# Shared-expert schedule: steps 4–6 moved ahead of the routed-tile loop, partial sums split into five parts over PSUM banks, late combines and gathers re-paced

A Trainium2 kernel in raw Bass, reviewed for correctness before it was run.

## The reference

~~~python
import numpy as np
import jax
import jax.numpy as jnp
def _softmax(x, axis=-1):
    return jax.nn.softmax(x, axis=axis)
def _gelu(x):
    return jax.nn.gelu(x, approximate=True)
def _silu(x):
    return jax.nn.silu(x)
def _sigmoid(x):
    return jax.nn.sigmoid(x)
def _layernorm(x, axis=-1, eps=1e-05):
    m = jnp.mean(x, axis=axis, keepdims=True)
    v = jnp.var(x, axis=axis, keepdims=True)
    return (x - m) / jnp.sqrt(v + eps)
def _scatter_add(tgt, idx, src, axis=0):
    return tgt.at[idx].add(src)
def _segment_sum(src, seg, n):
    return jax.ops.segment_sum(src, seg, n)
kernel_name = 'mk_adaln_d1_jaxref_r8_88c12a'
def setup_inputs(seed: int=0):
    np.random.seed(seed)
    _w = jnp.asarray
    def _L0_attn_setup():
        import math
        import jax, jax.numpy as jnp
        import numpy as np
        B, T, D = (2, 256, 256)
        NH, NKV = (32, 8)
        HD = D // NH
        key = jax.random.key(seed)
        kx, kq, kk, kv, ko = jax.random.split(key, 5)
        s = 1.0 / math.sqrt(D)
        return {'x': jax.random.normal(kx, (B, T, D), dtype=jnp.float32), 'wq': jax.random.normal(kq, (D, NH * HD), dtype=jnp.float32) * s, 'wk': jax.random.normal(kk, (D, NKV * HD), dtype=jnp.float32) * s, 'wv': jax.random.normal(kv, (D, NKV * HD), dtype=jnp.float32) * s, 'wo': jax.random.normal(ko, (NH * HD, D), dtype=jnp.float32) * s}
    _L0_attn_in = _L0_attn_setup()
    def _L0_ffn_setup():
        import jax, jax.numpy as jnp
        import numpy as np
        TOP_K = 4
        key = jax.random.key(seed)
        ks = jax.random.split(key, 8)
        B, S, D, E, H, HS = (2, 256, 256, 16, 128, 512)
        scaled = lambda k, shape, fan: jax.random.normal(k, shape, jnp.float32) * fan ** (-0.5)
        return {'x': jax.random.normal(ks[0], (B, S, D), jnp.float32), 'w_router': scaled(ks[1], (D, E), D), 'we1': scaled(ks[2], (E, D, H), D), 'we3': scaled(ks[3], (E, D, H), D), 'we2': scaled(ks[4], (E, H, D), H), 'ws1': scaled(ks[5], (D, HS), D), 'ws3': scaled(ks[6], (D, HS), D), 'ws2': scaled(ks[7], (HS, D), HS)}
    _L0_ffn_in = _L0_ffn_setup()
    _L0_c = _w((lambda *s: np.random.randn(*s).astype(np.float32) * 0.05)(2, 256))
    _L0_wmod = _w((lambda *s: np.random.randn(*s).astype(np.float32) * 0.05)(256, 6 * 256) * 256 ** (-0.5))
    _d = {'L0_attn_x': _L0_attn_in['x'], 'L0_attn_wq': _L0_attn_in['wq'], 'L0_attn_wk': _L0_attn_in['wk'], 'L0_attn_wv': _L0_attn_in['wv'], 'L0_attn_wo': _L0_attn_in['wo'], 'L0_ffn_w_router': _L0_ffn_in['w_router'], 'L0_ffn_we1': _L0_ffn_in['we1'], 'L0_ffn_we3': _L0_ffn_in['we3'], 'L0_ffn_we2': _L0_ffn_in['we2'], 'L0_ffn_ws1': _L0_ffn_in['ws1'], 'L0_ffn_ws3': _L0_ffn_in['ws3'], 'L0_ffn_ws2': _L0_ffn_in['ws2'], 'L0_c': _L0_c, 'L0_wmod': _L0_wmod}
    _x0 = _d['L0_attn_x']
    _d['L0_attn_x'] = jax.random.normal(jax.random.fold_in(jax.random.key(seed), 1), (2, 1024, 256), dtype=_x0.dtype)
    del _x0
    return _d
def reference(L0_attn_x, L0_attn_wq, L0_attn_wk, L0_attn_wv, L0_attn_wo, L0_ffn_w_router, L0_ffn_we1, L0_ffn_we3, L0_ffn_we2, L0_ffn_ws1, L0_ffn_ws3, L0_ffn_ws2, L0_c, L0_wmod):
    def _L0_attn_ref(x, wq, wk, wv, wo):
        import math
        import jax, jax.numpy as jnp
        import numpy as np
        B, T, D = (2, 256, 256)
        NH, NKV = (32, 8)
        HD = D // NH
        bsz, seqlen, _ = x.shape
        q = (x @ wq).reshape(bsz, seqlen, NH, HD).transpose(0, 2, 1, 3)
        k = (x @ wk).reshape(bsz, seqlen, NKV, HD).transpose(0, 2, 1, 3)
        v = (x @ wv).reshape(bsz, seqlen, NKV, HD).transpose(0, 2, 1, 3)
        rep = NH // NKV
        k = jnp.repeat(k, rep, axis=1)
        v = jnp.repeat(v, rep, axis=1)
        att = jnp.einsum('bhqd,bhkd->bhqk', q.astype(jnp.float32), k.astype(jnp.float32)) / math.sqrt(HD)
        mask = jnp.triu(jnp.ones((seqlen, seqlen), dtype=bool), k=1)
        att = jnp.where(mask[None, None, :, :], -jnp.inf, att)
        att = jax.nn.softmax(att, axis=-1)
        y = jnp.einsum('bhqk,bhkd->bhqd', att, v.astype(jnp.float32)).astype(q.dtype)
        y = y.transpose(0, 2, 1, 3).reshape(bsz, seqlen, NH * HD)
        return y @ wo
    def _L0_ffn_ref(x, w_router, we1, we3, we2, ws1, ws3, ws2):
        import jax, jax.numpy as jnp
        import numpy as np
        TOP_K = 4
        B, S, D = x.shape
        T = B * S
        E = w_router.shape[1]
        xt = x.reshape(T, D)
        probs = jax.nn.softmax(xt @ w_router, axis=-1)
        top_w, top_i = jax.lax.top_k(probs, TOP_K)
        top_w = top_w / jnp.sum(top_w, axis=-1, keepdims=True)
        cw = jnp.zeros((T, E), xt.dtype).at[jnp.arange(T)[:, None], top_i].add(top_w)
        g = jax.nn.silu(jnp.einsum('td,edh->teh', xt, we1)) * jnp.einsum('td,edh->teh', xt, we3)
        g = g * cw[:, :, None]
        moe_out = jnp.einsum('teh,ehd->td', g, we2)
        shared = jax.nn.silu(xt @ ws1) * (xt @ ws3) @ ws2
        k = TOP_K
        out = shared / (k + 1) + moe_out * (k / (k + 1))
        return out.reshape(B, S, D)
    x = L0_attn_x
    mod = (_silu(L0_c) @ L0_wmod).reshape(L0_c.shape[0], 6, 1, -1)
    sa, ca, ga, sb, cb, gb = (mod[:, 0], mod[:, 1], mod[:, 2], mod[:, 3], mod[:, 4], mod[:, 5])
    ga = (2 * (ga >= 0) - 1) * jnp.maximum(jnp.abs(ga), 0.25)
    gb = (2 * (gb >= 0) - 1) * jnp.maximum(jnp.abs(gb), 0.25)
    h = _layernorm(x, axis=-1) * (1 + ca) + sa
    x = x + ga * _L0_attn_ref(h, L0_attn_wq, L0_attn_wk, L0_attn_wv, L0_attn_wo)
    h = _layernorm(x, axis=-1) * (1 + cb) + sb
    x = x + gb * _L0_ffn_ref(h, L0_ffn_w_router, L0_ffn_we1, L0_ffn_we3, L0_ffn_we2, L0_ffn_ws1, L0_ffn_ws3, L0_ffn_ws2)
    return x
_drawn_inputs = setup_inputs
def setup_inputs(seed=0):
    import zlib
    import numpy as np
    out = dict(_drawn_inputs(seed))
    spreads = {}
    factors = {}
    for name, (base, spread) in spreads.items():
        noise = np.random.default_rng([zlib.crc32(name.encode()), seed]).standard_normal(out[name].shape)
        drawn = base * np.exp(spread * noise) if base else spread * noise
        out[name] = jnp.asarray(drawn.astype(out[name].dtype))
    for name, factor in factors.items():
        out[name] = (out[name] * factor).astype(out[name].dtype)
    return out
~~~

## The kernel before

This version passed the check below.

Parts that the change does not touch are left out, as marked.

~~~python
import math
from contextlib import ExitStack
import concourse.bass as bass
from concourse import mybir
F32 = mybir.dt.float32
F32R = mybir.dt.float32r
U32 = mybir.dt.uint32
ALU = mybir.AluOpType
ACT = mybir.ActivationFunctionType
AX = mybir.AxisListType
P = 128
B, T, D = 2, 1024, 256
NH, NKV, HD = 32, 8, 8
REP = NH // NKV
DC = D // P
TT = 512
TJ = TT // P
NT = B * T // P
NPASS = B * T // TT
GROUPS = B * NKV
TC = T // P
E, H, HS, TOPK = 16, 128, 512, 4
NS = HS // H
TILES = T * TOPK // P + E - 1
NTILE = B * TILES
ROUTES = TC * TOPK
WCOLS = DC * 2 * H + D
W13 = DC * 2 * H
EPS = 1e-5
SCALE = HD ** -0.5
LEAST = -3.0e38
PROD = 4 * HD
STACK = PROD + 2
SPAN, BEFORE, STEP, LATER = 4, 50, 33, 27
# ... lines 35 to 38 left out
STEPS = half_steps(0) + half_steps(1)
NSTEP = len(STEPS)
SCORE_SLOTS = sum(n for _, _, n in STEPS)
# ... lines 42 to 48 left out
WIDE = [(P, (0, 2), (0, 4, 2), 0, 0, True), (2 * P, (0, 2), (2, 3, 1), 0, 2, False),
# ... lines 50 to 54 left out
NARROW = [(hp, 1, 5) for hp in range(2)] + [(hp, 0, 7) for hp in range(2)] + \
    [(hp, hh, 6) for hh in range(2) for hp in range(2)] + [(hp, 1, 7) for hp in range(2)]
NPAIR = len(WIDE)
DIFFS = 3
DIFF_AT = {(1, 1): (2, 1), (6, 2): (0, 2), (8, 1): (1, 2)}
SLOT_ORDER = [(s, k) for s in range(NSTEP) for k in range(3 if (s, 2) in DIFF_AT else 2)]
DIFF_FREE = (0, 8 - NPAIR, 4)
FIRST_KY = 4
FIRST_IDLE = 8
SLOTS = 3
FIRST, AHEAD = 4, 5
NBUF = 3
LAG = 2
VB = 2 * (HD + 1)
# ... lines 69 to 76 left out
def block_kernel(nc, x_in, wq_in, wk_in, wv_in, wo_in, wr_in, we1_in, we3_in, we2_in,
                 ws1_in, ws3_in, ws2_in, c_in, wmod_in, out):
    m_dram = nc.dram_tensor("max_rows", (GROUPS, 2, REP * TC, 4, 32), F32, kind="Internal").ap()
    y_dram = nc.dram_tensor("y_sums", (GROUPS, P, TT), F32, kind="Internal").ap()
    r_dram = nc.dram_tensor("row_reciprocals", (1, NH, T), F32, kind="Internal").ap()
# ... lines 82 to 84 left out
    with whole:
        def sb(stack, name, shape, dt):
            return stack.enter_context(nc.sbuf_tensor(name, shape, dt))
        def sem(name):
            return whole.enter_context(nc.semaphore(name))
        psum = whole.enter_context(nc.psum_tensor("psum", [P, 8, 512], F32))
# ... lines 91 to 109 left out
        xs = [nc.dram_tensor(f"x_sorted{b}", (TILES * P, D), F32, kind="Internal").ap() for b in range(B)]
        ys = [nc.dram_tensor(f"y_sorted{b}", (TILES * P, D), F32, kind="Internal").ap() for b in range(B)]
# ... lines 112 to 128 left out
        def variances(dve, link, b, sqrt_ready):
# ... lines 130 to 133 left out
            link(ins)
            dve.tensor_scalar(sd[:, tiles], mv[:, tiles, 1], EPS, None, ALU.add).then_inc(sqrt_ready, 1)
        def deviations(dve, link, b, sqrt_done):
            tiles = slice(b * TC, (b + 1) * TC)
            dve.wait_ge(sqrt_done, b + 1)
            link(dve.reciprocal(rstd[:, tiles], sd[:, tiles]))
        def square_roots(act, b, ready, done):
            tiles = slice(b * TC, (b + 1) * TC)
            act.wait_ge(ready, b + 1)
            act.activation(sd[:, tiles], sd[:, tiles], ACT.Sqrt).then_inc(done, 1)
        def normalise(dve, tile, xn):
            for j in range(TJ):
# ... lines 146 to 151 left out
        class Routing:
            def __init__(self, b, scratch):
                def part(at, *shape):
                    flat = scratch[:, at:at + math.prod(shape)]
                    if len(shape) == 1:
# ... lines 157 to 167 left out
                self.at, self.under, self.expert = part(1488, ROUTES), part(256, TILES, E), part(1408, TILES)
            def logits(self, dve, link, psum_logits):
                link(dve.tensor_reduce(out=self.lmax, in_=psum_logits, axis=AX.X, op=ALU.max))
                dve.tensor_tensor(out=self.lg, in0=psum_logits, in1=self.lmax.unsqueeze(2).to_broadcast([P, TC, E]),
# ... lines 172 to 199 left out
            def ranks(self, pe, to):
                hits = self.hits.rearrange("p j e -> p (j e)")
                pe.wait_ge(hits_s, self.b + 1)
                pe.matmul(to[:, 0:P], earlier, hits, start=True, stop=True)
                pe.matmul(to[:, P:2 * P], ones, hits, start=True, stop=True).then_inc(rank_full, 1)
            def totals(self, dve, link, psum_ranks, tiles):
                counts = psum_ranks[:, P:2 * P].rearrange("p (j e) -> p j e", e=E)
# ... lines 207 to 244 left out
        KX, KU, KD, KY = 0, T, T + TT, 2 * T
        KM, KROW = KY + TT, KY + T
# ... lines 247 to 257 left out
        q_dram = nc.dram_tensor("q_parts", (2, GROUPS, HD, 2, REP // 2, T), F32, kind="Internal").ap()
        k_dram = nc.dram_tensor("k_parts", (GROUPS * HD, 2, KROW), F32, kind="Internal").ap()
        K_OUT = [[(KY, 0, TT), (KX, 0, 3 * P), (KX + 3 * P, 0, P), (KU, 0, TT)],
                 [(KY + TT, 0, TT), (KX + TT, 0, 3 * P), (KX + TT + 3 * P, 0, P)]]
        PASS_OUT = [16 * (2 * DC + len(outs)) for outs in K_OUT]
# ... lines 263 to 304 left out
        FIRST_LOADS, LOADS, KEY_LOADS = 16 * 8, 16 * 10, 16 * 4
        MODCOLS = [1, 0, 4, 3]
        GATES = (2, 5)
        wmod_view = wmod_in.rearrange("(c p) n -> p c n", p=P)
        QKV = DC + 1
# ... lines 310 to 319 left out
        DIAG = [s for s, (half, blocks, _) in enumerate(STEPS) if blocks[0] >= half * (TC // 2)]
        NDIAG = len(DIAG)
        l_in, r_out, l_recip = sem("l_loaded"), sem("r_out"), sem("l_reciprocal")
        l32_in, r32_done, spread, pick_s = [sem(f"l32_loaded_{k}") for k in range(2)], sem("r32_done"), sem("r32_spread"), sem("pick_ready")
        y_in = [sem(f"y_loaded_{k}") for k in range(NPASS)]
        wo_done, yn_pool, yn_dve, att_full = sem("wo_gated_done"), sem("yn_by_pool"), sem("yn_by_dve"), sem("att_full")
        var2, sqrt2, xn2_done = sem("var2_ready"), sem("sqrt2_done"), sem("xn2_done")
        resid, xt2_full, xt2_read = sem("residual_done"), sem("xt2_full"), sem("xt2_read")
        h2_dve, h2_act, hi_dve, hi_act, h2_lo_s, h2_lo1_s = [sem(n) for n in (
            "h2_by_dve", "h2_by_act", "h2_high_by_dve", "h2_high_by_act", "h2_low_done", "h2_low1_done")]
        lg_full = sem("logits_full")
        lg_banks = 6, 5
        O_BANKS, LATE_BANKS, T_BANKS = (4, 5), (4, 6), ((4, 5), (4, 5), (4, 5), (6, 7))
        DOWN_BANKS = (2, 2, 4, 6)
        def up_bank(q):
            if q == 1 or q > 2 * NS + 1 and q % 2:
                return 2
            return 6 if q > NS and q % 2 else 0
        def used_before(q):
            return max([p for p in range(q) if up_bank(p) == up_bank(q)], default=-1)
        up1_full, up3_full, silu_done, mult_done = sem("up1_full"), sem("up3_full"), sem("silu_done"), sem("mult_done")
        def sums_in(eng, n):
            b, at = n // 2, n % 2 * (HD + 1)
            for m in range(DC):
                src = y_dram[b * NKV + 4 * m:b * NKV + 4 * m + 4].rearrange("g (h r) t -> g h r t", r=32)
# ... lines 345 to 381 left out
        def q_parts_out(eng, n, m):
# ... lines 383 to 385 left out
            for part in range(2):
                eng.dma_start(q_dram[m, gs, :, part, :, toks], q_parts[half][:, part, m, :].bitcast(F32)).then_inc(qk_out[n - 1], 16)
        def turned_x(pe, n):
            half = (n - 1) % 2
# ... lines 390 to 401 left out
        def router(pe, n):
# ... lines 403 to 410 left out
            for j in range(TJ):
                tile = (n - 1) * TJ + j
                for c in range(DC):
                    last = pe.matmul(to[:, tile % TC * E:(tile % TC + 1) * E], h2[:, half, c, j * P:(j + 1) * P], wr_sb[:, c, :],
                                     start=(c == 0), stop=(c == DC - 1))
            last.then_inc(lg_full, 1)
        sorted_s = [sem(f"x_sorted_{b}") for b in range(B)]
        AMONG = {8: (0,)}
        SCATTERED = 8
# ... lines 420 to 461 left out
        def up(pe, q):
            b, at, e = q // (2 * NS), q // NS % 2 * TT, q % NS
            for m, (freed, full) in enumerate(((silu_done, up1_full), (mult_done, up3_full))):
                if used_before(q) >= 0:
                    pe.wait_ge(freed, used_before(q) + 1)
                if q == 0 and m == 0:
                    pe.wait_ge(hi_dve, 2 * DC)
                    pe.wait_ge(h2_lo_s, 2)
                    pe.wait_ge(lo2, NS)
                n = 0
                for w, h in ((w_hi, h2_hi[b]), (w_lo, h2_hi[b]), (w_hi, h2_lo[b])):
                    for c in range(DC):
                        col = c * 2 * H + m * H
                        last = pe.matmul(bank[up_bank(q) + m][:], w[:, e, col:col + H], h[:, c, at:at + TT],
                                         start=(n == 0), stop=(n == 5))
                        n += 1
                last.then_inc(full, 1)
        def late_reciprocals(dve, half):
            dve.wait_ge(l32_in[half], 16)
# ... lines 481 to 490 left out
        OUT_GROUP, OUT_STEP = GROUPS - 3, 6
        OUT_AT = begun(OUT_GROUP, OUT_STEP)
        def pairs(group, s):
            return range(begun(group, s), begun(group, s + 1) if s + 1 < NSTEP else begun(group + 1, 0))
        with nc.Block() as block:
            @block.sync
            def _(sp):
                def x_load(q):
                    sp.dma_start(x_sb[:, q * TJ:(q + 1) * TJ, :], x_view[:, q * TJ:(q + 1) * TJ, :]).then_inc(x_s[q], 16)
                def wmod_load(first, n, loaded):
                    cols = slice(first * D, (first + n) * D)
                    sp.dma_start(wmod_sb[:, :, cols], wmod_view[:, :, cols]).then_inc(loaded, 16)
# ... lines 503 to 576 left out
                for group in range(GROUPS):
# ... lines 578 to 609 left out
                    elif group in (NKV + 3, NKV + 4):
                        n = group - NKV - 3
                        sp.wait_ge(r_out, 32)
                        sp.wait_ge(v_done, NPASS)
                        sums_in(sp, n)
                        recips_in(sp, n)
# ... lines 616 to 620 left out
            def _(pool):
                pool.memset(ident[:], 0.0).then_inc(ident_s, 1)
                pool.wait_ge(ident_s, 1)
                pool.affine_select(out=ident[:, :], in_=ident[:, :], compare_op=ALU.not_equal, fill=1.0, base=0,
# ... lines 625 to 696 left out
                for group in range(GROUPS):
                    for s, (half, blocks, _) in enumerate(STEPS):
# ... lines 699 to 731 left out
                        if s == 6 and group == NKV + 3:
                            pool.wait_ge(wor_s, 32)
                            pool.wait_ge(v_done, NPASS)
                            pool.wait_ge(gate_made, 1)
                            for b in range(B):
# ... lines 737 to 749 left out
                scatter(pool, 0, 6)
                pool.wait_ge(up1_full, 1)
                scatter(pool, 0, 7)
            @block.scalar
            def _(act):
                for b in range(B):
                    act.dma_start(c_sb[:, :, b], c_in[b, :].rearrange("(c p) -> p c", p=P),
                                  allow_slow_non_contiguous=True).then_inc(c_in_s, 16)
                act.wait_ge(c_in_s, 32)
                act.activation(c_sb[:], c_sb[:], ACT.Silu).then_inc(c_silu, 1)
                def q_marks(buf):
                    act.activation(qs[buf][:].rearrange("p h (n k) -> p (h n) k", k=P),
# ... lines 762 to 887 left out
            def _(pe):
# ... lines 889 to 1026 left out
                def narrow(n):
# ... lines 1028 to 1032 left out
                    pe.matmul(bank[narrow_bank][:], qs[buf][rows, hh, i * P:(i + 1) * P], km[buf][rows, KU:KU + TT],
                              start=True, stop=True).then_inc(narrow_full, 1)
                def released(group, s, slot):
                    before = SLOT_ORDER.index((s, slot)) - 2
# ... lines 1037 to 1044 left out
                    elif group + DIFF_AT[s, slot][1] < GROUPS:
                        which, ahead = DIFF_AT[s, slot]
                        pe.wait_ge(over_done, DIFFS * (group + ahead) + which + 1)
                def differences(group, which, first):
                    buf = group % NBUF
                    if which == 0:
# ... lines 1051 to 1121 left out
                for n in range(begun(0, 0)):
# ... lines 1123 to 1137 left out
                    if n == FIRST_IDLE:
                        pe.wait_ge(v_done, NPASS)
                    for _ in range(3 if n >= FIRST_IDLE else 0):
                        pe.matmul(bank[k_bank][:, 0:P], ident[:], ident[:], start=True, stop=True)
                pe.wait_ge(v_done, NPASS)
                for group in range(GROUPS):
                    for s in range(NSTEP):
# ... lines 1145 to 1169 left out
            def _(dve):
# ... lines 1171 to 1248 left out
                def wide(n):
                    w, (h0, h1), tiles, _, slot, _ = WIDE[n % NPAIR]
                    dve.wait_ge(wide_full, n + 1)
                    dve.tensor_reduce(out=max_parts[:, :, h0:h1, slice(*tiles), slot],
                                      in_=psum[:, wide_bank:wide_bank + 2, :].rearrange("p a (s w) -> p (a s) w", w=w),
                                      axis=AX.X, op=ALU.max).then_inc(wide_free, 1)
                def narrow(n):
                    group = n // NPAIR
# ... lines 1257 to 1259 left out
                    if i < TC - 2:
                        dve.tensor_reduce(out=to, in_=bank[narrow_bank][:], axis=AX.X, op=ALU.max).then_inc(narrow_free, 1)
                    elif i == TC - 2:
                        dve.wait_ge(over_done, DIFFS * group + 2)
                        m = 2 * hp + hh
                        scores = bank[narrow_bank].rearrange("p (a t) -> p a t", a=2)
                        dve.tensor_tensor_reduce(out=scores, in0=scores, in1=over6[:, m:REP + 1:REP - m, :], scale=1.0, scalar=LEAST,
                                                 op0=ALU.add, op1=ALU.max, accum_out=to).then_inc(narrow_free, 1)
                    else:
                        dve.wait_ge(over_done, DIFFS * group + 2 * hh + 1)
                        dve.tensor_tensor_reduce(out=bank[narrow_bank][:], in0=bank[narrow_bank][:], in1=over[:, hp, :], scale=1.0,
                                                 scalar=LEAST, op0=ALU.add, op1=ALU.max, accum_out=to).then_inc(narrow_free, 1)
                def negated(group):
                    dve.wait_ge(wide_free, NPAIR * (group + 1))
                    dve.wait_ge(narrow_free, NPAIR * (group + 1))
                    dve.tensor_reduce(out=neg_max[:], in_=max_parts[:].rearrange("p a h i s -> p (a h i) s"),
                                      axis=AX.X, op=ALU.max, negate=True).then_inc(neg_done, 1)
                    dve.wait_ge(neg_done, group + 1)
                    if group:
# ... lines 1279 to 1315 left out
                for n in (1, 2):
                    toks = slice((n - 1) * TT, n * TT)
                    dve.wait_ge(hi_dve, DC * n)
                    dve.tensor_tensor(out=h2_lo[0][:, :, toks], in0=h2[:, n - 1], in1=h2_hi[0][:, :, toks].bitcast(F32),
                                      op=ALU.subtract).then_inc(h2_lo_s, 1)
                dve.wait_ge(lg_full, 2)
                route[0].logits(dve, chain.link, bank[lg_banks[0]][:, 0:P].rearrange("p (j e) -> p j e", e=E))
                ranked = bank[lg_banks[0]][:, 2 * P:4 * P]
# ... lines 1324 to 1344 left out
        NX, NY, NG = 4, 4, 4
# ... lines 1346 to 1353 left out
            "g_high_done", "g_low_done", "down_done", "shared_read", "shared_added")]
        d4, d5 = sem("dve_chain4"), sem("dve_chain5")
        x_in_s = [sem(f"tile_loaded_{k}") for k in range(NX)]
        y_out_s = [sem(f"tile_out_{k}") for k in range(NY)]
        t_full, t_read, u_full, t_silu, t_mult, g_full, g_read, y_full, y_copied = [sem(n) for n in (
            "tile_turned", "tile_shifted", "tile_up", "tile_silu", "tile_mult", "tile_g_turned", "tile_g_read", "tile_down", "tile_y_copied")]
        rows_in_s, begun_s, combined, o_out = [sem(f"rows_gathered_{k}") for k in range(NG)], sem("combine_begun"), sem("combined"), sem("out_written")
        X_BANKS, U_BANKS, G_BANK, Y_BANKS = (0, 1), (2, 3), 4, (6, 7)
        AHEAD_T, STORE_LAG = 2, 8
        LATE_COMBINE = [7, 9, 10, 11, 13, 14, 15]
        RANK_AT, FIRST_COMBINE = 9, TILES + 11
        ROUTED_AT = RANK_AT + 7
        FRONT, STEPS_S = NS, NPASS * NS
        def stored(eng, tiles):
            for k in range(NY):
                eng.wait_ge(y_out_s[k], 16 * len(range(k, tiles, NY)))
        with nc.Block() as block:
            @block.sync
            def _(sp):
                for q in range(E // 4):
                    es = slice(4 * q, 4 * q + 4)
                    for w, src in enumerate((we1_in, we3_in)):
# ... lines 1376 to 1388 left out
                    sp.wait_ge(y_copied, k + 1)
                    sp.dma_start(ys[b][kk * P:(kk + 1) * P, :], yt[:, k % NY, :]).then_inc(y_out_s[k % NY], 16)
                for i in range(NTILE + STORE_LAG):
                    if i < NTILE:
                        load(i)
                    if i >= STORE_LAG:
                        store(i - STORE_LAG)
                for h in range(2 * NPASS):
                    tiles = slice(h * TJ // 2, (h + 1) * TJ // 2)
                    sp.wait_ge(shared_done, h + 1)
                    sp.wait_ge(combined, tiles.stop)
                    sp.dma_start(out_view[:, tiles, :], x_sb[:, tiles, :]).then_inc(o_out, 16)
                sp.wait_ge(o_out, 16 * 2 * NPASS)
            @block.gpsimd
            def _(pool):
                def gather(b):
                    stored(pool, (b + 1) * TILES)
                    if b == 0:
                        pool.wait_ge(sorted_s[1], 16 * ROUTES)
                    for j in range(TC):
                        n = b * TC + j
                        if n >= NG:
                            pool.wait_ge(combined, n - NG + 1)
                        for r in range(TOPK):
                            k = j * TOPK + r
                            if b == 0:
                                pool.wait_ge(u_full, TILES + STORE_LAG // 2 + k)
                            elif r == 0:
                                pool.wait_ge(up1_full, FRONT + 2 + j)
                            elif r == 2:
                                pool.wait_ge(down_done, FRONT + 1 + j)
                            pool.indirect_dma_start(out=rows[n % NG][:, r, :], out_offset=None, in_=ys[b],
                                                    in_offset=bass.IndirectOffsetOnAxis(ap=posi[:, b, k:k + 1], axis=0))\
                                .then_inc(rows_in_s[n % NG], 16)
                def scatters(*some):
                    for k in some:
                        scatter(pool, 0, k)
                scatters(8, 9)
                for m in range(DC):
                    pool.wait_ge(spread, DC + m + 1)
                    scatters(10 + 2 * m, 11 + 2 * m)
                pool.wait_ge(up1_full, 3)
                scatters(14, 15)
                pool.wait_ge(up3_full, 3)
                scatters(16, 17)
                pool.wait_ge(att_full, 6)
                scatters(18)
                pool.wait_ge(down_done, 1)
                scatters(19, 20)
                pool.wait_ge(down_done, 2)
                scatters(21)
                pool.wait_ge(up1_full, 4)
                scatters(22)
                pool.wait_ge(up3_full, 4)
                scatters(23)
                pool.wait_ge(down_done, 3)
                scatters(24, 25)
                for c in range(2 * DC):
                    pool.wait_ge(xt2_full, 2 * DC + c + 1)
                    scatters(26 + c)
                pool.wait_ge(up1_full, 5)
                scatters(30)
                pool.wait_ge(up3_full, 5)
# ... lines 1452 to 1459 left out
            def _(act):
                def high(q):
                    act.wait_ge(mult_done, q + 1)
                    if q >= 2:
                        act.wait_ge(down_done, q - 1)
                    act.activation(g_hi[q % 2], mid[:, q % 2, :], ACT.Copy).then_inc(ghi_done, 1)
                def shared_silu(q):
                    act.wait_ge(up1_full, q + 1)
                    if q >= 2:
                        act.wait_ge(glo_done, q - 1)
                    act.activation(mid[:, q % 2, :], bank[up_bank(q)][:], ACT.Silu).then_inc(silu_done, 1)
                def h2_of(n):
                    half = (n - 1) % 2
# ... lines 1473 to 1486 left out
                def silu(k):
                    act.wait_ge(u_full, k + 1)
                    if k >= 2:
                        act.wait_ge(g_full, k - 1)
                    act.activation(tm[:, k % 2, :], bank[U_BANKS[k % 2]][:, 0:P], ACT.Silu).then_inc(t_silu, 1)
                def combine_begin(n):
                    b, j = n // TC, n % TC
                    act.wait_ge(rows_in_s[n % NG], 16 * TOPK * (n // NG + 1))
# ... lines 1495 to 1499 left out
                shared_silu(1)
                high(1)
                shared_silu(2)
                high(2)
                square_roots(act, 1, var2, sqrt2)
                shared_silu(3)
                high(3)
                h2_of(3)
                h2_of(4)
                shared_silu(FRONT)
                high(FRONT)
                act.wait_ge(lg_ready, 2)
                act.activation(route[1].lg, route[1].lg, ACT.Exp).then_inc(lg_exp, 1)
                act.activation(tm[:, 1, 0:1], sd[:, 0:1], ACT.Silu)
                for i in range(-AHEAD_T, NTILE):
                    if i >= 0:
                        silu(i)
                    if i + AHEAD_T < NTILE:
                        shifted_rows(i + AHEAD_T)
                    if i >= FIRST_COMBINE - 1 and (i - FIRST_COMBINE + 1) % 4 == 0 and (i - FIRST_COMBINE + 1) // 4 < TC:
                        combine_begin((i - FIRST_COMBINE + 1) // 4)
                for q in range(FRONT + 1, STEPS_S):
                    shared_silu(q)
                    high(q)
                    if q in LATE_COMBINE:
                        combine_begin(TC + LATE_COMBINE.index(q))
                combine_begin(NT - 1)
            @block.tensor
            def _(pe):
                def down(q):
                    t, e = q // NS, q % NS
                    pe.wait_ge(glo_done, q + 1)
                    if q == 0:
                        pe.wait_ge(mult_done, 2)
                    elif q == NS:
                        pe.wait_ge(t_mult, NTILE)
                    elif q == 2 * NS:
                        pe.wait_ge(g_read, NTILE)
                        pe.wait_ge(pos_ready, 2)
                    elif q == 3 * NS:
                        pe.wait_ge(mult_done, 2 * NS + 2)
                    for js in (range(TJ),) if q < STEPS_S - 1 else (range(TJ // 2), range(TJ // 2, TJ)):
                        for n, (g, w) in enumerate(((g_hi, w_hi), (g_lo, w_hi), (g_hi, w_lo))):
                            for j in js:
                                first = e == 0 and n == 0 and j % 2 == 0
                                last = pe.matmul(bank[DOWN_BANKS[t] + j // 2][:, (j % 2) * D:(j % 2 + 1) * D],
                                                 g[q % 2][:, j * P:(j + 1) * P], w[:, e, W13:WCOLS], start=first,
                                                 stop=(e == NS - 1 and w is w_lo), skip_group_check=True)
                        last.then_inc(down_done, 1)
                def turned_rows(k):
                    pe.wait_ge(x_in_s[k % NX], 16 * (k // NX + 1))
                    if k >= 2:
                        pe.wait_ge(t_read, k - 1)
                    else:
                        pe.wait_ge(silu_done, FRONT + 1)
                        pe.wait_ge(mult_done, FRONT + 1)
                    for c in range(DC):
                        last = pe.transpose(bank[X_BANKS[k % 2]][:, c * P:(c + 1) * P], xg[:, k % NX, c * P:(c + 1) * P], ident[:])
# ... lines 1558 to 1560 left out
                def up_rows(k):
                    if k % 4 == 0:
                        some = regs[k % 8:k % 8 + min(4, NTILE - k)]
                        pe.wait_ge(of_tile_s, 1 if k + 4 <= TILES else 2)
                        pe.reg_load(some, of_tile[0:1, k:k + len(some)])
                        for n, reg in enumerate(some):
                            expert[k + n] = pe.snap(reg, min_val=0, max_val=E - 1)
                    if k == 0:
                        pe.wait_ge(w_in, 16 * 5 * E // 4)
                    pe.wait_ge(t_read, k + 1)
                    if k >= 2:
                        pe.wait_ge(t_mult, k - 1)
                    else:
                        pe.wait_ge(shared_read, 2)
                    for c in range(DC):
                        last = pe.matmul(bank[U_BANKS[k % 2]][:, 0:2 * H], xt[:, k % 2, c * P:(c + 1) * P],
                                         w_all[:, bass.ds(expert[k], 1), c * 2 * H:(c + 1) * 2 * H].rearrange("p a n -> p (a n)"),
                                         start=(c == 0), stop=(c == DC - 1))
                    last.then_inc(u_full, 1)
                def turned_g(k):
                    pe.wait_ge(t_mult, k + 1)
                    if k:
                        pe.wait_ge(g_read, k)
                    else:
                        pe.wait_ge(hi_act, 2 * DC)
                    pe.transpose(bank[G_BANK][:, 0:P], tm[:, k % 2, :], ident[:]).then_inc(g_full, 1)
                def down_rows(k):
                    pe.wait_ge(g_read, k + 1)
                    if k >= 2:
                        pe.wait_ge(y_copied, k - 1)
                    pe.matmul(bank[Y_BANKS[k % 2]][:, 0:D], gt[:, k % 2, :],
                              w_all[:, bass.ds(expert[k], 1), W13:WCOLS].rearrange("p a n -> p (a n)"),
                              start=True, stop=True).then_inc(y_full, 1)
                for m in range(DC):
                    reciprocals(pe, 4, m)
                up(pe, 2)
                output(pe, 4)
                down(0)
                down(1)
                up(pe, 3)
                down(2)
                turned_x(pe, 3)
                turned_x(pe, 4)
                up(pe, FRONT)
                down(3)
                router(pe, 3)
                router(pe, 4)
                pe.wait_ge(hi_act, 2 * DC)
                for _ in range(6):
                    pe.matmul(bank[Y_BANKS[1]][:, 0:P], ident[:], ident[:], start=True, stop=True)
                for i in range(-AHEAD_T, NTILE + 2):
                    if 0 <= i < NTILE:
                        up_rows(i)
                    if i + AHEAD_T < NTILE:
                        turned_rows(i + AHEAD_T)
                    if 1 <= i <= NTILE:
                        turned_g(i - 1)
                    if i >= 2:
                        down_rows(i - 2)
                    if i == RANK_AT:
                        route[1].ranks(pe, bank[lg_banks[1]][:, 2 * P:4 * P])
                pe.wait_ge(t_read, NTILE)
                pe.wait_ge(y_copied, NTILE)
                up(pe, FRONT + 1)
                down(FRONT)
                up(pe, FRONT + 2)
                for q in range(FRONT + 3, STEPS_S):
                    if q == 2 * NS + 3:
                        pe.wait_ge(shared_read, 4)
                    up(pe, q)
                    down(q - 2)
                down(STEPS_S - 2)
                down(STEPS_S - 1)
            @block.vector
            def _(dve):
                chain = Chain(dve, d4, 0)
                link = chain.link
                def late_low(n):
                    toks = slice((n - 3) * TT, (n - 2) * TT)
                    dve.wait_ge(hi_act, DC * (n - 2))
                    dve.tensor_tensor(out=h2_lo[1][:, :, toks], in0=h2[:, n - 3], in1=h2_hi[1][:, :, toks].bitcast(F32),
                                      op=ALU.subtract).then_inc(h2_lo1_s, 1)
                def shared_mult(q):
                    dve.wait_ge(silu_done, q + 1)
                    dve.wait_ge(up3_full, q + 1)
                    dve.tensor_tensor(out=mid[:, q % 2, :], in0=mid[:, q % 2, :], in1=bank[up_bank(q) + 1][:], op=ALU.mult).then_inc(mult_done, 1)
                def low(q):
                    dve.wait_ge(ghi_done, q + 1)
                    dve.tensor_tensor(out=g_lo[q % 2], in0=mid[:, q % 2, :], in1=g_hi[q % 2].bitcast(F32), op=ALU.subtract).then_inc(glo_done, 1)
                def shared_sum(t):
                    b = t // 2
                    for half in range(2):
                        dve.wait_ge(down_done, NS * (t + 1) + (half if t == NPASS - 1 else 0))
                        tiles = slice(t * TJ + 2 * half, t * TJ + 2 * half + 2)
                        if 2 * t + half:
                            dve.wait_ge(shared_done, 2 * t + half)
                        dve.tensor_tensor(out=gated, in0=bank[DOWN_BANKS[t] + half][:].rearrange("p (j d) -> p j d", j=2),
                                          in1=gate[:, 1, b:b + 1, :].to_broadcast([P, 2, D]), op=ALU.mult).then_inc(shared_read, 1)
                        dve.wait_ge(shared_read, 2 * t + half + 1)
                        dve.tensor_tensor(out=x_sb[:, tiles, :], in0=x_sb[:, tiles, :], in1=gated, op=ALU.add).then_inc(shared_done, 1)
                def product(k):
                    dve.wait_ge(t_silu, k + 1)
                    dve.tensor_tensor(out=tm[:, k % 2, :], in0=tm[:, k % 2, :], in1=bank[U_BANKS[k % 2]][:, P:2 * P],
                                      op=ALU.mult).then_inc(t_mult, 1)
                def turned_out(k):
                    dve.wait_ge(g_full, k + 1)
                    if k >= 2:
                        dve.wait_ge(y_full, k - 1)
                    dve.tensor_copy(gt[:, k % 2, :], bank[G_BANK][:, 0:P]).then_inc(g_read, 1)
                def products_out(k):
# ... lines 1671 to 1673 left out
                    dve.tensor_tensor(out=yt[:, k % NY, :], in0=bank[Y_BANKS[k % 2]][:, 0:D], in1=gate[:, 1, k // TILES, :],
                                      op=ALU.mult).then_inc(y_copied, 1)
                def combine_part(n, part):
                    b, j = n // TC, n % TC
                    a = acc[:, n % 2, :]
# ... lines 1679 to 1683 left out
                    else:
                        dve.tensor_tensor(out=x_sb[:, n, :], in0=x_sb[:, n, :], in1=a, op=ALU.add).then_inc(combined, 1)
                def combine(n):
                    for part in range(TOPK):
                        combine_part(n, part)
# ... lines 1689 to 1695 left out
                residual(dve, link, 4)
                variances(dve, link, 1, var2)
                low(2)
                deviations(dve, link, 1, sqrt2)
                normal(dve, 3)
                shared_mult(3)
                normal(dve, 4)
                low(3)
                route[0].experts(dve, link)
                shared_sum(0)
                late_low(3)
                late_low(4)
                shared_mult(FRONT)
                low(FRONT)
                dve.wait_ge(lg_full, NPASS)
                route[1].logits(dve, link, bank[lg_banks[1]][:, 0:P].rearrange("p (j e) -> p j e", e=E))
                ranked = bank[lg_banks[1]][:, 2 * P:4 * P]
                for i in range(NTILE + 2):
                    if i < NTILE:
                        product(i)
                    if 1 <= i <= NTILE:
                        turned_out(i - 1)
                    if i >= 2:
                        products_out(i - 2)
                    if i == RANK_AT - 5:
# ... lines 1721 to 1734 left out
                        route[1].weights(dve, link)
                    elif i == RANK_AT + 6:
                        route[1].experts(dve, link)
                    if FIRST_COMBINE <= i < FIRST_COMBINE + 4 * TC:
                        combine_part((i - FIRST_COMBINE) // 4, (i - FIRST_COMBINE) % 4)
                for q in range(FRONT + 1, STEPS_S):
                    shared_mult(q)
                    low(q)
                    if q in (2 * NS, 3 * NS):
                        shared_sum(q // NS - 1)
                    if q in LATE_COMBINE:
                        combine(TC + LATE_COMBINE.index(q))
                combine(NT - 1)
                shared_sum(NPASS - 1)
        moe.close()
_INS = ["L0_attn_x", "L0_attn_wq", "L0_attn_wk", "L0_attn_wv", "L0_attn_wo", "L0_ffn_w_router", "L0_ffn_we1",
        "L0_ffn_we3", "L0_ffn_we2", "L0_ffn_ws1", "L0_ffn_ws3", "L0_ffn_ws2", "L0_c", "L0_wmod"]
def kernel(**inputs):
    import numpy as _np
    import concourse.bacc as _bacc
    from concourse import mybir as _mybir
    from concourse.bass_utils import run_bass_kernel_spmd as _run
    nc = _bacc.Bacc("TRN2", target_bir_lowering=False, num_devices=1)
    arrays, args = {}, []
    for name in _INS:
# ... lines 1760 to 1764 left out
        args.append(nc.dram_tensor(f"in_{name}_dram", a.shape, _mybir.dt.from_np(a.dtype), kind="ExternalInput").ap())
    args.append(nc.dram_tensor("out_0_dram", (B, T, D), _mybir.dt.float32, kind="ExternalOutput").ap())
# ... lines 1767 to 1770 left out
~~~

## The change

The change fills the stretch before the routed-expert tile loop with more shared-expert work, so that TensorE does useful matmuls there instead of six dummy ones. `FRONT` grows from 4 to 6, and pass 1's down-projection is split in two: steps 4–5 accumulate in banks 6/7 and are added to the residual before the loop, and steps 6–7 accumulate in banks 2/3 after it. A `SUMS` table replaces `DOWN_BANKS`, and the semaphore counts follow the part number. The late combines are spread anew, and the pacing waits on batch 1's gathers are dropped.

~~~diff
--- before.py
+++ after.py
@@ -329,11 +329,11 @@
             "h2_by_dve", "h2_by_act", "h2_high_by_dve", "h2_high_by_act", "h2_low_done", "h2_low1_done")]
         lg_full = sem("logits_full")
         lg_banks = 6, 5
         O_BANKS, LATE_BANKS, T_BANKS = (4, 5), (4, 6), ((4, 5), (4, 5), (4, 5), (6, 7))
-        DOWN_BANKS = (2, 2, 4, 6)
+        SUMS = [(0, range(0, 4), 2), (1, range(4, 6), 6), (1, range(6, 8), 2), (2, range(8, 12), 4), (3, range(12, 16), 6)]
         def up_bank(q):
-            if q == 1 or q > 2 * NS + 1 and q % 2:
+            if q in (1, NS + 1) or q > 2 * NS + 1 and q % 2:
                 return 2
             return 6 if q > NS and q % 2 else 0
         def used_before(q):
             return max([p for p in range(q) if up_bank(p) == up_bank(q)], default=-1)
@@ -467,8 +467,10 @@
                 if q == 0 and m == 0:
                     pe.wait_ge(hi_dve, 2 * DC)
                     pe.wait_ge(h2_lo_s, 2)
                     pe.wait_ge(lo2, NS)
+                elif q == NS + 1 and m == 0:
+                    pe.wait_ge(shared_read, 2)
                 n = 0
                 for w, h in ((w_hi, h2_hi[b]), (w_lo, h2_hi[b]), (w_hi, h2_lo[b])):
                     for c in range(DC):
                         col = c * 2 * H + m * H
@@ -1359,12 +1361,12 @@
             "tile_turned", "tile_shifted", "tile_up", "tile_silu", "tile_mult", "tile_g_turned", "tile_g_read", "tile_down", "tile_y_copied")]
         rows_in_s, begun_s, combined, o_out = [sem(f"rows_gathered_{k}") for k in range(NG)], sem("combine_begun"), sem("combined"), sem("out_written")
         X_BANKS, U_BANKS, G_BANK, Y_BANKS = (0, 1), (2, 3), 4, (6, 7)
         AHEAD_T, STORE_LAG = 2, 8
-        LATE_COMBINE = [7, 9, 10, 11, 13, 14, 15]
+        LATE_COMBINE = [9, 10, 11, 12, 14, 15]
         RANK_AT, FIRST_COMBINE = 9, TILES + 11
         ROUTED_AT = RANK_AT + 7
-        FRONT, STEPS_S = NS, NPASS * NS
+        FRONT, STEPS_S = NS + 2, NPASS * NS
         def stored(eng, tiles):
             for k in range(NY):
                 eng.wait_ge(y_out_s[k], 16 * len(range(k, tiles, NY)))
         with nc.Block() as block:
@@ -1394,9 +1396,10 @@
                     if i >= STORE_LAG:
                         store(i - STORE_LAG)
                 for h in range(2 * NPASS):
                     tiles = slice(h * TJ // 2, (h + 1) * TJ // 2)
-                    sp.wait_ge(shared_done, h + 1)
+                    last_sum = max(p for p, (t, _, _) in enumerate(SUMS) if t == h // 2)
+                    sp.wait_ge(shared_done, 2 * last_sum + h % 2 + 1)
                     sp.wait_ge(combined, tiles.stop)
                     sp.dma_start(out_view[:, tiles, :], x_sb[:, tiles, :]).then_inc(o_out, 16)
                 sp.wait_ge(o_out, 16 * 2 * NPASS)
             @block.gpsimd
@@ -1412,12 +1415,8 @@
                         for r in range(TOPK):
                             k = j * TOPK + r
                             if b == 0:
                                 pool.wait_ge(u_full, TILES + STORE_LAG // 2 + k)
-                            elif r == 0:
-                                pool.wait_ge(up1_full, FRONT + 2 + j)
-                            elif r == 2:
-                                pool.wait_ge(down_done, FRONT + 1 + j)
                             pool.indirect_dma_start(out=rows[n % NG][:, r, :], out_offset=None, in_=ys[b],
                                                     in_offset=bass.IndirectOffsetOnAxis(ap=posi[:, b, k:k + 1], axis=0))\
                                 .then_inc(rows_in_s[n % NG], 16)
                 def scatters(*some):
@@ -1505,13 +1504,15 @@
                 shared_silu(3)
                 high(3)
                 h2_of(3)
                 h2_of(4)
-                shared_silu(FRONT)
-                high(FRONT)
+                shared_silu(NS)
+                high(NS)
                 act.wait_ge(lg_ready, 2)
                 act.activation(route[1].lg, route[1].lg, ACT.Exp).then_inc(lg_exp, 1)
-                act.activation(tm[:, 1, 0:1], sd[:, 0:1], ACT.Silu)
+                for q in range(NS + 1, FRONT + 1):
+                    shared_silu(q)
+                    high(q)
                 for i in range(-AHEAD_T, NTILE):
                     if i >= 0:
                         silu(i)
                     if i + AHEAD_T < NTILE:
@@ -1522,17 +1523,19 @@
                     shared_silu(q)
                     high(q)
                     if q in LATE_COMBINE:
                         combine_begin(TC + LATE_COMBINE.index(q))
-                combine_begin(NT - 1)
+                for n in range(TC + len(LATE_COMBINE), NT):
+                    combine_begin(n)
             @block.tensor
             def _(pe):
                 def down(q):
-                    t, e = q // NS, q % NS
+                    e = q % NS
+                    part, steps, at = [(p, steps, at) for p, (_, steps, at) in enumerate(SUMS) if q in steps][0]
                     pe.wait_ge(glo_done, q + 1)
                     if q == 0:
                         pe.wait_ge(mult_done, 2)
-                    elif q == NS:
+                    elif q == SUMS[2][1].start:
                         pe.wait_ge(t_mult, NTILE)
                     elif q == 2 * NS:
                         pe.wait_ge(g_read, NTILE)
                         pe.wait_ge(pos_ready, 2)
@@ -1540,12 +1543,12 @@
                         pe.wait_ge(mult_done, 2 * NS + 2)
                     for js in (range(TJ),) if q < STEPS_S - 1 else (range(TJ // 2), range(TJ // 2, TJ)):
                         for n, (g, w) in enumerate(((g_hi, w_hi), (g_lo, w_hi), (g_hi, w_lo))):
                             for j in js:
-                                first = e == 0 and n == 0 and j % 2 == 0
-                                last = pe.matmul(bank[DOWN_BANKS[t] + j // 2][:, (j % 2) * D:(j % 2 + 1) * D],
+                                first = q == steps.start and n == 0 and j % 2 == 0
+                                last = pe.matmul(bank[at + j // 2][:, (j % 2) * D:(j % 2 + 1) * D],
                                                  g[q % 2][:, j * P:(j + 1) * P], w[:, e, W13:WCOLS], start=first,
-                                                 stop=(e == NS - 1 and w is w_lo), skip_group_check=True)
+                                                 stop=(q == steps.stop - 1 and w is w_lo), skip_group_check=True)
                         last.then_inc(down_done, 1)
                 def turned_rows(k):
                     pe.wait_ge(x_in_s[k % NX], 16 * (k // NX + 1))
                     if k >= 2:
@@ -1569,10 +1572,8 @@
                         pe.wait_ge(w_in, 16 * 5 * E // 4)
                     pe.wait_ge(t_read, k + 1)
                     if k >= 2:
                         pe.wait_ge(t_mult, k - 1)
-                    else:
-                        pe.wait_ge(shared_read, 2)
                     for c in range(DC):
                         last = pe.matmul(bank[U_BANKS[k % 2]][:, 0:2 * H], xt[:, k % 2, c * P:(c + 1) * P],
                                          w_all[:, bass.ds(expert[k], 1), c * 2 * H:(c + 1) * 2 * H].rearrange("p a n -> p (a n)"),
                                          start=(c == 0), stop=(c == DC - 1))
@@ -1587,8 +1588,10 @@
                 def down_rows(k):
                     pe.wait_ge(g_read, k + 1)
                     if k >= 2:
                         pe.wait_ge(y_copied, k - 1)
+                    else:
+                        pe.wait_ge(shared_read, k + 3)
                     pe.matmul(bank[Y_BANKS[k % 2]][:, 0:D], gt[:, k % 2, :],
                               w_all[:, bass.ds(expert[k], 1), W13:WCOLS].rearrange("p a n -> p (a n)"),
                               start=True, stop=True).then_inc(y_full, 1)
                 for m in range(DC):
@@ -1600,15 +1603,17 @@
                 up(pe, 3)
                 down(2)
                 turned_x(pe, 3)
                 turned_x(pe, 4)
-                up(pe, FRONT)
+                up(pe, NS)
                 down(3)
                 router(pe, 3)
                 router(pe, 4)
+                up(pe, NS + 1)
+                down(NS)
+                up(pe, FRONT)
+                down(NS + 1)
                 pe.wait_ge(hi_act, 2 * DC)
-                for _ in range(6):
-                    pe.matmul(bank[Y_BANKS[1]][:, 0:P], ident[:], ident[:], start=True, stop=True)
                 for i in range(-AHEAD_T, NTILE + 2):
                     if 0 <= i < NTILE:
                         up_rows(i)
                     if i + AHEAD_T < NTILE:
@@ -1625,9 +1630,9 @@
                 down(FRONT)
                 up(pe, FRONT + 2)
                 for q in range(FRONT + 3, STEPS_S):
                     if q == 2 * NS + 3:
-                        pe.wait_ge(shared_read, 4)
+                        pe.wait_ge(shared_read, 6)
                     up(pe, q)
                     down(q - 2)
                 down(STEPS_S - 2)
                 down(STEPS_S - 1)
@@ -1646,18 +1651,19 @@
                     dve.tensor_tensor(out=mid[:, q % 2, :], in0=mid[:, q % 2, :], in1=bank[up_bank(q) + 1][:], op=ALU.mult).then_inc(mult_done, 1)
                 def low(q):
                     dve.wait_ge(ghi_done, q + 1)
                     dve.tensor_tensor(out=g_lo[q % 2], in0=mid[:, q % 2, :], in1=g_hi[q % 2].bitcast(F32), op=ALU.subtract).then_inc(glo_done, 1)
-                def shared_sum(t):
+                def shared_sum(part):
+                    t, steps, at = SUMS[part]
                     b = t // 2
                     for half in range(2):
-                        dve.wait_ge(down_done, NS * (t + 1) + (half if t == NPASS - 1 else 0))
+                        dve.wait_ge(down_done, steps.stop + (half if t == NPASS - 1 else 0))
                         tiles = slice(t * TJ + 2 * half, t * TJ + 2 * half + 2)
-                        if 2 * t + half:
-                            dve.wait_ge(shared_done, 2 * t + half)
-                        dve.tensor_tensor(out=gated, in0=bank[DOWN_BANKS[t] + half][:].rearrange("p (j d) -> p j d", j=2),
+                        if 2 * part + half:
+                            dve.wait_ge(shared_done, 2 * part + half)
+                        dve.tensor_tensor(out=gated, in0=bank[at + half][:].rearrange("p (j d) -> p j d", j=2),
                                           in1=gate[:, 1, b:b + 1, :].to_broadcast([P, 2, D]), op=ALU.mult).then_inc(shared_read, 1)
-                        dve.wait_ge(shared_read, 2 * t + half + 1)
+                        dve.wait_ge(shared_read, 2 * part + half + 1)
                         dve.tensor_tensor(out=x_sb[:, tiles, :], in0=x_sb[:, tiles, :], in1=gated, op=ALU.add).then_inc(shared_done, 1)
                 def product(k):
                     dve.wait_ge(t_silu, k + 1)
                     dve.tensor_tensor(out=tm[:, k % 2, :], in0=tm[:, k % 2, :], in1=bank[U_BANKS[k % 2]][:, P:2 * P],
@@ -1701,15 +1707,20 @@
                 shared_mult(3)
                 normal(dve, 4)
                 low(3)
                 route[0].experts(dve, link)
+                shared_mult(NS)
+                low(NS)
                 shared_sum(0)
+                dve.wait_ge(lg_full, NPASS)
+                route[1].logits(dve, link, bank[lg_banks[1]][:, 0:P].rearrange("p (j e) -> p j e", e=E))
                 late_low(3)
+                shared_mult(NS + 1)
+                low(NS + 1)
                 late_low(4)
                 shared_mult(FRONT)
                 low(FRONT)
-                dve.wait_ge(lg_full, NPASS)
-                route[1].logits(dve, link, bank[lg_banks[1]][:, 0:P].rearrange("p (j e) -> p j e", e=E))
+                shared_sum(1)
                 ranked = bank[lg_banks[1]][:, 2 * P:4 * P]
                 for i in range(NTILE + 2):
                     if i < NTILE:
                         product(i)
@@ -1740,13 +1751,14 @@
                 for q in range(FRONT + 1, STEPS_S):
                     shared_mult(q)
                     low(q)
                     if q in (2 * NS, 3 * NS):
-                        shared_sum(q // NS - 1)
+                        shared_sum(q // NS)
                     if q in LATE_COMBINE:
                         combine(TC + LATE_COMBINE.index(q))
-                combine(NT - 1)
-                shared_sum(NPASS - 1)
+                shared_sum(len(SUMS) - 1)
+                for n in range(TC + len(LATE_COMBINE), NT):
+                    combine(n)
         moe.close()
 _INS = ["L0_attn_x", "L0_attn_wq", "L0_attn_wk", "L0_attn_wv", "L0_attn_wo", "L0_ffn_w_router", "L0_ffn_we1",
         "L0_ffn_we3", "L0_ffn_we2", "L0_ffn_ws1", "L0_ffn_ws3", "L0_ffn_ws2", "L0_c", "L0_wmod"]
 def kernel(**inputs):
~~~

## The check

The check is the build for the chip, then a run in the instruction-level simulator with its race detector on. The run must end, and the outputs must be finite and agree with the reference within bounds. The ways it can end:

A. it passes
B. a data race: two accesses to the same memory (SBUF, PSUM or DRAM) that nothing orders, a PSUM bank conflict among them
C. a semaphore race: a wait that different increments can meet, or an increment or clear that is not ordered with a wait and can change what the wait sees
D. deadlock or hang: instructions wait on each other for ever, whether the build finds the cycle, the simulator stops, or the run times out
E. NaN or inf turns up in an output or on the way
F. wrong values: finite, but they differ from the reference by more than the check allows
G. a read of memory that was never written or still holds another tile's data, or an access out of bounds
H. the build refuses the kernel: no space, an operand or instruction that the hardware rules do not allow, or a check of the builder such as low-precision accumulation
I. the chip stops the program with an error

## The review, before the run

**Banks 2/3.**
- Steps 0–3 accumulate here and `shared_sum(0)` reads them.
- `up(5)` now writes here too. `used_before(5)` is 1, which says nothing about the sums, but the added `pe.wait_ge(shared_read, 2)` covers both halves.
- `up_rows(0/1)` lost its `shared_read` wait. It needs step 5's readers finished. `turned_rows(0)` runs earlier on PE and waits for `silu_done` and `mult_done` at `FRONT + 1` = 7, which is enough.
- `down(6)` waits for `t_mult` at `NTILE`, since `SUMS[2][1].start` is 6.
- `up(11)` waits for `shared_read` 6, and part 2 supplies increments 5 and 6.

**Banks 6/7.**
- `turned_x(pe, 4)` fills them and ACT's `h2_of(4)` reads them. `down(4)` then overwrites them before `pe.wait_ge(hi_act, 2 * DC)`, which used to stand ahead of any new write to bank 7.
- The order still holds. `down(4)` waits for `glo_done` 5, hence `ghi_done` 5, hence `high(NS)`, which ACT issues after `h2_of(4)`.
- `down_rows(0)` and `down_rows(1)` wait for `shared_read` 3 and 4, the two halves of part 1.
- `up(7)` has `used_before` = −1, but it follows `y_copied >= NTILE`.
- `down(12)` waits for `mult_done` 10, which releases `up(9)`.

**Banks 0/1 and 4/5.** `up(6)` waits for step 4's readers. `turned_rows` waits for step 6's, and `up(8)` follows `t_read >= NTILE`. `down(8)` keeps `g_read` and `pos_ready`. The batch 1 logits in bank 5 are read before the ranks, which need `hits_s` 2.

**Accumulation flags.** `first` is set at steps 0, 4, 6, 8 and 12, on even `j` only. The odd `j` finds its bits cleared by the same bank's start, so it overwrites, in line with the PSUM page of the Trainium skill. `stop` falls on steps 3, 5, 7, 11 and 15.

**Counts.**
- `down_done` ends at 15 + 2 = 17. Part 4 waits for 16 and 17, part 1 for 6, part 2 for 8.
- `shared_done` and `shared_read` each end at 10.
- Output waits come to 1, 2, 5, 6, 7, 8, 9, 10, so pass 1 goes out only after both its parts.
- Batch 1 has six combines in the loop and two after it, identically on ACT and DVE. `combined` reaches 16.

**Deadlock.**
- DVE runs `shared_mult(4)`, then `shared_sum(0)`, then the logits. PE runs `up(4)`, `down(3)`, both routers, then `up(5)`.
- `up(5)` needs only `shared_sum(0)`, which needs `down(3)`. ACT's `lg_ready` 2 needs the routers, which precede `up(5)`. No cycle.
- At step 11, `shared_sum(2)` needs `down(7)`, issued at q = 9. `shared_sum(3)` needs `down(11)`, issued at q = 13, which needs only `low(11)`.

**Buffer reuse.** `mid` and `g_hi` keep their two-step distance through `glo_done >= q - 1` and `down_done >= q - 1`. `rows` is still released by `combined`, so the removed gather waits were only pacing. Each `rows_in_s` has one generation in flight.

**x_sb.** At q = 12, and after `shared_sum(4)`, a combine follows a sum on the same tiles. Both run on DVE, and the combine's accumulation comes between them, with the wait of `link` behind each of its steps. The previous version had the opposite direction, with the wait for `shared_read` between the combine and the sum's add.

**Names and numerics.** `shared_read` is a closure variable, evaluated only at q = 5, after its definition. All visible uses of `DOWN_BANKS` are gone. Splitting the gated sum changes only rounding.

**Least trust.** The storage behind `gated`, `route[1]`'s scratch and `acc` is not shown. `route[1].logits` now precedes `late_low`, and `shared_sum(1)` writes `gated` while the logits are live. ACT's `combine_begin` can now overlap `shared_sum(3)` and `shared_sum(4)`. If any of these buffers share bytes, the new order races or corrupts. The scratch offsets visible end at 1520, which would fit a separate region, and nothing shown indicates sharing.

Chances: A 0.74, B 0.12, C 0.02, D 0.04, E 0.01, F 0.04, G 0.01, H 0.02, I 0.00.
Forecast: A

## The result

The version passed the check. It also gave the right result on a Trainium2 chip.

## Which parts matter

Each of these was run through the same check:

- the change without its part at lines 1398 to 1513 (from `sp.wait_ge(shared_done, h + 1)`) of the kernel before: deadlocked ("DeadlockException: Deadlock detected! / simulate(): machine quiescent with 40 timeline(s) still parked — deadlock: /   core 0 I-12538: parked on SemWait { wait: SyncWait { sync_type: semaphore, id: 217, ant_name: Some("silu_done"), wait_mode: sem_ge_imm, wait_value: Some(5), wait_reg: None }, receive_overhead_ns: 11 }")

## Why

The change moves the rest of step 4, all of step 5, and step 6 up to its down-projection ahead of the routed-tile loop. It holds because PE, ACT and DVE all carry the new order, and, by the code, because each reused bank has a wait that covers its last reader, directly or through a chain.

**The order over three engines (shown by the left-out part).** The run without the part at lines 1398 to 1513 keeps ACT's old list, while `FRONT` is already 6. The code orders then stand as follows.

- ACT: `shared_silu(3)`, `high(3)`, `h2_of(3)`, `h2_of(4)`, then `shared_silu(FRONT)`, which is step 6 and waits for `up1_full` 7. Steps 0 to 3 have raised `silu_done` to 4.
- PE: `up(pe, NS)`, `down(3)`, both routers, `up(pe, NS + 1)`, `down(NS)`, `up(pe, FRONT)`.
- DVE: `shared_mult(NS)`, `low(NS)`, `shared_sum(0)`.

DVE's `shared_mult(NS)` waits for `silu_done` 5. ACT's next increment of `silu_done` stands behind `up1_full` 7, which only `up(6)` raises. On PE, `up(6)` comes after `up(5)`, which waits for `shared_read` 2. Those two increments come from `shared_sum(0)`, which on DVE stands behind `shared_mult(NS)`.

The cycle is closed, and the tool's `silu_done` with `wait_value: Some(5)` fits it. The kept version breaks it with `shared_silu(NS)`, `high(NS)` before the Exp and the loop `for q in range(NS + 1, FRONT + 1)` after it.

That part also contains the output wait and the gather waits. The run stopped before either could be judged.

**Banks 2 and 3.** `shared_sum(0)` reads the sums of steps 0 to 3 there, and `up(5)` writes there next. `used_before(5)` is 1, so the usual wait knows nothing of the sums. The line `elif q == NS + 1 and m == 0: pe.wait_ge(shared_read, 2)` orders the two. Without it the first matmul of `up(5)` could overwrite sums still being read (not run).

**Banks 6 and 7.** `down(4)` writes where `turned_x(pe, 4)` left data for `h2_of(4)`. It waits for `glo_done` 5, which follows `low(4)`, which follows `ghi_done` 5 from `high(NS)`, issued on ACT after `h2_of(4)`. Afterwards `down_rows(0)` and `down_rows(1)` wait for `shared_read` 3 and 4, the two halves of part 1. The old wait in `up_rows` could go because `turned_rows` waits for `mult_done` 7, which covers the readers of `up(5)` in banks 2 and 3.

**Two parts for one pass.** Pass 1 now has parts 1 and 2, so `shared_done` and `shared_read` end at 10. The output waits become 1, 2, 5, 6, 7, 8, 9, 10. The old `h + 1` would let pass 1's first half go out at 3, after steps 4 and 5 alone (not run). `first = q == steps.start` opens the new group at step 6. With the old `e == 0`, step 6 would not clear the bits left set by the tile loop, and by the PSUM page of the Trainium skill it would add onto stale data (not run).

**Not settled.** No run isolates the output wait, the dropped gather waits, the bank guards or the `SUMS` flags. By the code the gather waits were pacing only, since `combined` releases `rows` and `rows_in_s` announces them. The storage of `gated`, `acc` and the routing scratch lies in lines left out, and only the passing check and the right result on the chip speak for it.

## On a chip

A simulator pass runs one modelled timing, though its race detector also looks for accesses that nothing orders, while the PSUM page of the Trainium skill says that on the chip two engines in one bank and quadrant at the same time raise an error and can lose data. This version gave the right result on a Trainium2 chip, but nothing shown says under how many timings, or whether the new schedule is faster.

## The review in hindsight

The forecast was right. It was decided by tracing the reused banks to a named wait each, above all "the added `pe.wait_ge(shared_read, 2)` covers both halves" and the chain for `down(4)` from `glo_done` 5 through `high(NS)` to `h2_of(4)`. The output waits were also worked out as numbers.

The deadlock paragraph has a real gap. It says "`up(5)` needs only `shared_sum(0)`, which needs `down(3)`". On DVE, `shared_sum(0)` also stands behind `shared_mult(NS)` and `low(NS)`, and both need ACT's step 4. The paragraph gave DVE's order but did not follow it to `shared_silu(NS)` and `high(NS)` on ACT. That is the edge on which the run without the part deadlocks. "No cycle" was true, but the argument did not cover the edge on which that run closed a cycle.

The concern over shared storage of `gated`, `acc` and the scratch could not be closed from the visible lines, and it was rightly weighted below a pass.

## What to carry to other kernels

When steps are moved ahead of a loop, write out the new order for every engine that handles a step and walk each cumulative semaphore through it. Here, in the run without the part, one engine left on the old order skipped to step 6, and the wait for `silu_done` 5 was never met. A wait inherits everything its producer must do earlier on its own engine, so follow that list too. When one accumulation is split into two, recheck the start flag of the new group, since a matmul without it adds wherever the bits are still set.
